# A change to a kernel

A Trainium2 kernel in Tile for eight cores. Each change is traced through the code before it is run; then its result is given, and at the end why.

## The reference

~~~python
import numpy as np
import jax
import jax.numpy as jnp
def _softmax(x, axis=-1):
    return jax.nn.softmax(x, axis=axis)
def _gelu(x):
    return jax.nn.gelu(x, approximate=True)
def _silu(x):
    return jax.nn.silu(x)
def _sigmoid(x):
    return jax.nn.sigmoid(x)
def _layernorm(x, axis=-1, eps=1e-5):
    m = jnp.mean(x, axis=axis, keepdims=True)
    v = jnp.var(x, axis=axis, keepdims=True)
    return (x - m) / jnp.sqrt(v + eps)
def _scatter_add(tgt, idx, src, axis=0):
    return tgt.at[idx].add(src)
def _segment_sum(src, seg, n):
    return jax.ops.segment_sum(src, seg, n)
kernel_name = 'mk_rec_standalone_d1_rec_572006'
def setup_float32(seed: int = 0):
    np.random.seed(seed)
    _w = jnp.asarray
    def _rec_inputs():
        import jax
        import jax.numpy as jnp
        _rk = jax.random.key(0)
        r_x = -0.000520686 + 1.00062 * jax.random.normal(jax.random.fold_in(_rk, 1), (1024, 512), jnp.float32)
        return r_x
    r_x = _rec_inputs()
    def _L0_rec_setup():
        import jax, jax.numpy as jnp
        import numpy as np
        FEATURE_SIZE = 512
        MODEL_SIZE = 512
        EMBEDDING_SIZE = 64
        BATCH = 4096
        key = jax.random.key(0)
        k_x, k_w, k_lw, k_lb = jax.random.split(key, 4)
        x = jax.random.normal(k_x, (BATCH, FEATURE_SIZE), dtype=jnp.float32)
        weight = jax.random.uniform(k_w, (EMBEDDING_SIZE, FEATURE_SIZE, MODEL_SIZE), dtype=jnp.float32)
        bound = 1.0 / np.sqrt(FEATURE_SIZE)
        lin_w = jax.random.uniform(k_lw, (MODEL_SIZE, FEATURE_SIZE), dtype=jnp.float32, minval=-bound, maxval=bound)
        lin_b = jax.random.uniform(k_lb, (MODEL_SIZE,), dtype=jnp.float32, minval=-bound, maxval=bound)
        return {'x': x, 'weight': weight, 'lin_w': lin_w, 'lin_b': lin_b}
    _L0_rec_all = _L0_rec_setup()
    _L0_rec_in = {k: v for k, v in _L0_rec_all.items() if k in ('weight', 'lin_w', 'lin_b', )}
    del _L0_rec_all
    return {
        "r_x": r_x,
        "L0_rec_weight": _L0_rec_in["weight"],
        "L0_rec_lin_w": _L0_rec_in["lin_w"],
        "L0_rec_lin_b": _L0_rec_in["lin_b"],
    }
def reference_float32(r_x, L0_rec_weight, L0_rec_lin_w, L0_rec_lin_b):
    import jax
    import jax.numpy as jnp
    def _L0_rec_ref(x, weight, lin_w, lin_b):
        import jax, jax.numpy as jnp
        import numpy as np
        FEATURE_SIZE = 512
        MODEL_SIZE = 512
        EMBEDDING_SIZE = 64
        BATCH = 4096
        out_lin = x @ lin_w.T + lin_b
        xv = jnp.einsum('bf,efm->bem', x, weight)
        zp = jnp.einsum('bf,efm->bem', jnp.square(x), jnp.square(weight))
        interaction = 0.5 * jnp.sum(jnp.square(xv) - zp, axis=1)
        return out_lin + interaction
    y = _L0_rec_ref(r_x, L0_rec_weight, L0_rec_lin_w, L0_rec_lin_b)
    return y
def setup_inputs():
    return {k: jnp.asarray(v).astype(jnp.bfloat16) for k, v in setup_float32(0).items()}
def reference(**inputs):
    out = reference_float32(**{k: v.astype(jnp.float32) for k, v in inputs.items()})
    return jax.tree.map(lambda v: v.astype(jnp.bfloat16), out)
~~~

## The kernel

This version passes the check below.

~~~python
from concourse import mybir
from concourse.masks import make_identity
BF = mybir.dt.bfloat16
F32 = mybir.dt.float32
ALU = mybir.AluOpType
ACTF = mybir.ActivationFunctionType
ENG = mybir.EngineType
M = 64
E = 64
NB = 8
EC = 8
NC = E // EC
WP = ((4, 5), (6, 7))
POOL_W = (1, 2, 3, 4)
POOL_SQ = (1, 2, 3)
ACT_W = (0, 4, 5, 6, 7)
DVE_W = (0, 5, 6, 7)
def input_shard_spec():
    ax = ("core_a", "core_b", "hbm")
    return {
        "L0_rec_weight": (None, None, ax),
        "L0_rec_lin_w": (ax, None),
        "L0_rec_lin_b": (ax,),
    }
def kernel(tc, ins, outs):
    nc = tc.nc
    x, w, lw, lb = (ins[k] for k in ("r_x", "L0_rec_weight", "L0_rec_lin_w", "L0_rec_lin_b"))
    out = outs[0]
    with (
        tc.sbuf_pool(name="const", bufs=1) as cp,
        tc.sbuf_pool(name="work", bufs=4) as wp,
        tc.sbuf_pool(name="squares", bufs=16) as sp,
        tc.sbuf_pool(name="mid", bufs=8) as mp,
        tc.sbuf_pool(name="w2", bufs=2) as qp,
        tc.sbuf_pool(name="held", bufs=4) as hp,
        tc.psum_pool(name="ps", bufs=7) as pp,
        tc.psum_pool(name="ps1", bufs=1) as pp1,
    ):
        ident = cp.tile([128, 128], BF, name="ident")
        half = cp.tile([128, 128], BF, name="half")
        zt = cp.tile([128, 256], BF, name="zt")
        xb = [cp.tile([128, 512], BF, name=f"xb{t}") for t in range(NB)]
        wt = [cp.tile([128, EC, 4, M], BF, name=f"wt{k}") for k in range(NC)]
        tw = [[cp.tile([128, EC, 2, M], BF, name=f"tw{g}_{i}") for i in range(4)] for g in range(len(WP))]
        lwn = cp.tile([M, 512], BF, name="lwn")
        bias = cp.tile([128, M], BF, name="bias")
        xT = [cp.tile([128, 4, 128], BF, name=f"xT{t}") for t in range(NB)]
        x2T = [cp.tile([128, 4, 128], BF, name=f"x2T{t}") for t in range(NB)]
        sx = [[cp.tile([128, 2, 128], BF, name=f"sx{i}_{j}") for j in range(4)] for i in range(NB // 2)]
        lwT = cp.tile([128, 4, M], BF, name="lwT")
        s2 = cp.tile([128, 4, M], BF, name="s2")
        wacc = cp.tile([128, 4 * M], F32, name="wacc")
        waccp = cp.tile([128, 4 * M], F32, name="waccp")
        sq0 = [cp.tile([128, EC, M], BF, name=f"sq0_{t}") for t in range(NB)]
        qd = [cp.tile([128, EC, M], BF, name=f"qd{i}") for i in range(3)]
        accb = cp.tile([128, 4, M], BF, name="accb")
        r2 = cp.tile([128, NB, M], F32, name="r2")
        res = cp.tile([128, NB, M], BF, name="res")
        every = cp.tile([128, NB, 8, M], BF, name="every")
        lz = pp1.tile([128, NB, M], F32, name="lz")
        tiny = cp.tile([128, 1], F32, name="tiny")
        V = nc.vector
        xv = x.rearrange("(t p) f -> t p f", p=128)
        def load_w(k, a, b):
            nc.sync.dma_start(
                out=wt[k][:, a:b].rearrange("p e c m -> p e (c m)"),
                in_=w[k * EC + a:k * EC + b].rearrange("e (p c) m -> p e (c m)", c=4),
            )
        def load_x(t):
            nc.sync.dma_start(out=xb[t][:], in_=xv[t])
        V.memset(zt[:], 0.0)
        with tc.manual_schedule(engines={ENG.SP}):
            load_x(0)
            load_w(0, 0, 2)
            load_w(0, 2, 4)
            load_x(1)
            load_w(0, 4, 8)
            for t in range(2, NB):
                load_x(t)
            for k in range(1, NC):
                load_w(k, 0, EC)
        make_identity(nc, ident[:])
        nc.gpsimd.tensor_scalar_mul(half[:], ident[:], 0.5)
        clk = {"pe": 11800.0, "dve": 11800.0, "act": 11800.0}
        chains = []
        later = []
        room = [450.0]
        LAT = 200.0
        DEP = 127.0
        def push(ops, ready=None, gate=None, prio=5):
            chains.append([clk["pe"] if ready is None else ready, list(ops), gate, prio])
        def dve_now(cost, ready, fn):
            run_dve(ready)
            fn()
            clk["dve"] = max(clk["dve"], ready) + cost
            return clk["dve"]
        def act_now(cost, ready, fn):
            run_act(ready)
            fn()
            clk["act"] = max(clk["act"], ready) + cost
            return clk["act"]
        def run_dve(until):
            while chains:
                ok = [ch for ch in chains if ch[2] is None or ch[2]()]
                if not ok:
                    return
                hit = [ch for ch in ok if ch[0] <= clk["dve"]]
                ch = min(hit, key=lambda c: c[3]) if hit else min(ok, key=lambda c: c[0])
                start = max(clk["dve"], ch[0])
                if start >= until:
                    return
                cost, fn = ch[1].pop(0)
                fn()
                clk["dve"] = start + cost
                ch[0] = clk["dve"] + DEP
                if not ch[1]:
                    chains.remove(ch)
        def run_act(until):
            while True:
                it = min(later, key=lambda c: c[0]) if later else None
                start = max(clk["act"], it[0]) if it else until
                if start < until:
                    later.remove(it)
                    clk["act"] = start + it[1]
                    it[2](clk["act"])
                elif not (until - clk["act"] > room[0] and until < 1e8 and act_extra()):
                    return
        def tick(dt):
            clk["pe"] += dt
            run_act(clk["pe"])
            run_dve(clk["pe"])
        def drain():
            while later or chains:
                n = len(later) + sum(len(c[1]) for c in chains)
                run_act(1e9)
                run_dve(1e9)
                assert n > len(later) + sum(len(c[1]) for c in chains)
        def transpose_x(t):
            ps = pp.tile([128, 512], F32, name="mm")
            pt = ps[:].bitcast(BF)[:, 0:512].rearrange("p (c b) -> p c b", c=4)
            for c in range(4):
                nc.tensor.transpose(pt[:, c], xb[t][:].rearrange("b (p c) -> b c p", c=4)[:, c, :], ident[:])
            if t == 0:
                V.tensor_copy(xT[t][:, 0:2], pt[:, 0:2])
                nc.scalar.copy(xT[t][:, 2:4], pt[:, 2:4])
            else:
                V.tensor_copy(xT[t][:], pt)
        pend = {t: [] for t in range(NB)}
        seen = set()
        def mms(t, k, dst, a=0, b=EC):
            for c in range(4):
                nc.tensor.matmul(dst, xT[t][:, c, :], wt[k][:, a:b, c, :], start=c == 0, stop=c == 3)
        done = [0] * NB
        quad = {}
        run = []
        ran = []
        def quad_ap(t):
            return qd[t % 3][:]
        def add_square(t, ap, ready):
            p = pend[t]
            p.append(ap)
            if t == NB - 2 and t in seen:
                prev = run[-1] if run else quad_ap(t)
                def more(prev=prev):
                    V.tensor_add(nxt[:], prev, ap)
                nxt = mp.tile([128, EC, M], BF, name="s")
                run.append(nxt[:])
                n = len(run)
                push(
                    [(335, lambda: (more(), ran.append(n)))], ready + LAT,
                    lambda: done[t] == 1 and len(ran) == n - 1, 1,
                )
                return
            if len(p) < 4:
                return
            s = [None, None, None]
            def pair(i):
                def f():
                    s[i] = mp.tile([128, EC, M], BF, name="s")
                    V.tensor_add(s[i][:], p[2 * i], p[2 * i + 1])
                return f
            def both():
                if t in quad:
                    s[2] = mp.tile([128, EC, M], BF, name="s")
                else:
                    quad[t] = s[2] = qd[t % 3]
                V.tensor_add(s[2][:], s[0][:], s[1][:])
                done[t] += 1
            pend[t] = []
            ops = [(335, pair(0)), (335, pair(1)), (335, both)]
            if t in seen:
                push(ops + final_ops(t, s), ready + LAT)
            elif t == NB - 1:
                push(ops + [(202, lambda: V.tensor_add(accb[:], s[2][:, 0:4], s[2][:, 4:8]))], ready + LAT)
            else:
                push(ops, ready + LAT)
            seen.add(t)
        def square(t, src, ready, cost=478):
            sq = sp.tile([128, EC, M], BF, name="sq")
            end = act_now(cost, ready, lambda: nc.scalar.activation(sq[:], src, ACTF.Square))
            add_square(t, sq[:], end)
        def std(t, k):
            ps = pp.tile([128, EC, M], F32, name="mm")
            mms(t, k, ps[:])
            square(t, ps[:], clk["pe"] + 1052 + LAT)
        def sums_x(i, eng):
            a1, a2 = xT[2 * i], xT[2 * i + 1]
            S1, S2, S3, S4 = sx[i]
            return [
                (202, lambda: eng.tensor_add(S1[:], a2[:, 0:2], a2[:, 2:4])),
                (202, lambda: eng.tensor_sub(S3[:], a1[:, 0:2], a2[:, 0:2])),
                (202, lambda: eng.tensor_sub(S2[:], S1[:], a1[:, 0:2])),
                (202, lambda: eng.tensor_sub(S4[:], a1[:, 2:4], S2[:])),
            ]
        def sums_w(g):
            ka, kb = WP[g]
            T1, T2, T3, T4 = tw[g]
            b1, b2 = wt[ka], wt[kb]
            return [
                (602, lambda: V.tensor_sub(T1[:], b2[:, :, 0:2], b1[:, :, 0:2])),
                (602, lambda: V.tensor_sub(T3[:], b2[:, :, 2:4], b2[:, :, 0:2])),
                (602, lambda: V.tensor_sub(T2[:], b2[:, :, 2:4], T1[:])),
                (602, lambda: V.tensor_sub(T4[:], b1[:, :, 2:4], T2[:])),
            ]
        def block(i, on_step):
            t1, t2 = 2 * i, 2 * i + 1
            S1, S2, S3, S4 = sx[i]
            st = [{} for _ in WP]
            def bank(g, nm):
                st[g][nm] = pp.tile([128, EC, M], F32, name="mm")
            def prod(g, nm, lhs, lc, rhs, rc, first):
                ps = st[g][nm]
                for c in range(2):
                    nc.tensor.matmul(
                        ps[:], lhs[:, lc + c, :], rhs[:, :, rc + c, :], start=first and c == 0, stop=c == 1,
                        skip_group_check=True,
                    )
            def snap(g, bk, nm):
                st[g][nm] = mp.tile([128, EC, M], F32, name="snap")
                st[g][nm + "t"] = act_now(
                    478, clk["pe"] + 526 + LAT, lambda: nc.scalar.copy(st[g][nm][:], st[g][bk][:])
                )
            def combine(g, bk, nm, t):
                c = mp.tile([128, EC, M], BF, name="cm")
                end = dve_now(
                    602, max(st[g][nm + "t"], clk["pe"]) + LAT,
                    lambda: V.tensor_add(c[:], st[g][bk][:], st[g][nm][:]),
                )
                def sq_of(e):
                    sq = sp.tile([128, EC, M], BF, name="sq")
                    nc.scalar.activation(sq[:], c[:], ACTF.Square)
                    add_square(t, sq[:], e)
                later.append([end + LAT, 520, sq_of])
            late = []
            def step():
                tick(526)
                for f in late:
                    f()
                late.clear()
                on_step()
            G = range(len(WP))
            for g in G:
                bank(g, "A")
                prod(g, "A", xT[t1], 0, wt[WP[g][0]], 0, True)
                snap(g, "A", "a")
                step()
            for g in G:
                bank(g, "B")
                prod(g, "B", S3, 0, tw[g][2], 0, True)
                step()
            for g in G:
                prod(g, "A", S2, 0, tw[g][1], 0, False)
                snap(g, "A", "b")
                step()
            bank(0, "C")
            prod(0, "C", xT[t1], 2, wt[WP[0][0]], 2, True)
            step()
            late.append(lambda: combine(0, "C", "a", t1))
            for g in G:
                prod(g, "A", S1, 0, tw[g][0], 0, False)
                snap(g, "A", "u")
                step()
            bank(1, "C")
            prod(1, "C", xT[t1], 2, wt[WP[1][0]], 2, True)
            late.append(lambda: combine(0, "B", "u", t2))
            step()
            for g in G:
                prod(g, "A", S4, 0, wt[WP[g][1]], 2, False)
                square(t1, st[g]["A"][:], clk["pe"] + 526 + LAT)
                late.append((lambda: combine(1, "B", "u", t2)) if g == 0 else (lambda: combine(1, "C", "a", t1)))
                step()
            for g in G:
                prod(g, "B", xT[t2], 2, tw[g][3], 0, False)
                late.append(lambda g=g: combine(g, "B", "b", t2))
                step()
        def wsum_ops(k, q, eng, wa, first):
            h = qp.tile([128, 4, 4 * M], BF, name="wh" + ("v" if eng is V else "p"))
            h2 = qp.tile([128, 2, 4 * M], BF, name="wh2" + ("v" if eng is V else "p"))
            ops = [
                (602, lambda: eng.tensor_add(h[:], q[0][:], q[1][:])),
                (335, lambda: eng.tensor_add(h2[:], h[:, 0:2], h[:, 2:4])),
            ]
            if first:
                return ops + [(335, lambda: eng.tensor_add(wa[:], h2[:, 0], h2[:, 1]))]
            h3 = qp.tile([128, 4 * M], BF, name="wh3" + ("v" if eng is V else "p"))
            return ops + [
                (202, lambda: eng.tensor_add(h3[:], h2[:, 0], h2[:, 1])),
                (335, lambda: eng.tensor_add(wa[:], wa[:], h3[:])),
            ]
        def pool_wsq(k):
            wk = wt[k][:].rearrange("p e c m -> p e (c m)")
            q = [wp.tile([128, 4, 4 * M], BF, name="wqp") for _ in range(2)]
            for j in range(2):
                nc.gpsimd.tensor_mul(q[j][:], wk[:, 4 * j:4 * j + 4], wk[:, 4 * j:4 * j + 4])
            pool_sum(k, q)
        def pool_sum(k, q):
            for _, f in wsum_ops(k, q, nc.gpsimd, waccp, k == POOL_W[0]):
                f()
        act_q = [(k, j) for k in ACT_W for j in range(2)]
        wsd = [0]
        held = {}
        def act_extra():
            if not act_q or clk["act"] < (15500 if act_q[0][0] else 13500) + 1600 * act_q[0][0]:
                return False
            k, j = act_q.pop(0)
            if j == 0:
                act_extra.q = [(hp if k in POOL_W else wp).tile([128, 4, 4 * M], BF, name="wq") for _ in range(2)]
            wk = wt[k][:].rearrange("p e c m -> p e (c m)")
            nc.scalar.activation(act_extra.q[j][:], wk[:, 4 * j:4 * j + 4], ACTF.Square)
            clk["act"] += 947
            end = clk["act"]
            if j == 1 and k in DVE_W:
                ops = wsum_ops(k, act_extra.q, V, wacc, k == DVE_W[0])
                ops[-1] = (335, lambda f=ops[-1][1]: (f(), wsd.__setitem__(0, wsd[0] + 1)))
                n = DVE_W.index(k)
                push(ops, end + LAT, lambda: wsd[0] == n)
            elif j == 1:
                held[k] = act_extra.q
            return True
        def final_ops(t, s):
            r = {}
            def eight():
                r["e"] = mp.tile([128, EC, M], BF, name="s")
                V.tensor_add(r["e"][:], s[2][:], quad[t][:])
            def halves():
                r["h"] = wp.tile([128, 4, M], BF, name="h")
                V.tensor_add(r["h"][:], r["e"][:, 0:4], r["e"][:, 4:8])
            def red():
                r["r"] = wp.tile([128, M], F32, name="r")
                V.tensor_reduce(
                    r["r"][:], r["h"][:].rearrange("p e m -> p m e"), axis=mybir.AxisListType.X, op=ALU.add
                )
            def scale():
                V.scalar_tensor_tensor(
                    out=r2[:, t], in0=r["r"][:], scalar=0.5, in1=bias[:], op0=ALU.mult, op1=ALU.add
                )
                done[t] += 1
            return [(335, eight), (202, halves), (335, red), (135, scale)]
        ov = out.rearrange("(t p) n -> p t n", p=128)
        def send(cc, sem, a, b):
            ev = every[:, a:b]
            cc.remote_dma_broadcast_einops(ev, res[:, a:b], remote_sem=sem, repeat="R p t f -> S p t R f")
            cc.wait_inc(sem, 16, acquire=[ev])
            nc.sync.dma_start(out=ov[:, a:b, :], in_=ev.rearrange("p t r m -> p t (r m)"))
        def finish(cc, sem, a, b):
            V.tensor_add(res[:, a:b], r2[:, a:b], lz[:, a:b])
            send(cc, sem, a, b)
        with tc.manual_schedule(engines={ENG.PE, ENG.Activation, ENG.DVE, ENG.Pool}):
            nc.scalar.activation(tiny[:], zt[:, 0:1], ACTF.Square)
            nc.scalar.dma_start(out=lwn[:], in_=lw[:, :])
            nc.scalar.dma_start(out=bias[:], in_=lb[None, :].to_broadcast([128, M]))
            def warm(n):
                for _ in range(n):
                    nc.tensor.matmul(
                        lz[:].rearrange("p t m -> p (t m)")[:, 0:256], zt[:, 0:128], zt[:], start=True, stop=True
                    )
            warm(9)
            transpose_x(0)
            for t in range(NB):
                ps = pp.tile([128, EC, M], F32, name="mm")
                if t == 0:
                    warm(2)
                    mms(t, 0, ps[:, 0:2], 0, 2)
                    mms(t, 0, ps[:, 2:4], 2, 4)
                    transpose_x(1)
                    mms(t, 0, ps[:, 4:8], 4, 8)
                else:
                    for u in {1: (2,), 2: (3, 4)}.get(t, (t + 2,)):
                        if u < NB:
                            transpose_x(u)
                    mms(t, 0, ps[:])
                end = act_now(
                    478, clk["pe"] + 1700 + LAT,
                    lambda: nc.scalar.activation(sq0[t][:], ps[:], ACTF.Square),
                )
                if t < NB - 1:
                    add_square(t, sq0[t][:], end)
                if t == 3:
                    push(sums_x(0, V))
                tick((2100, 2000, 1300)[min(t, 2)])
                nc.gpsimd.tensor_mul(x2T[t][:], xT[t][:], xT[t][:])
            psl = pp.tile([128, 512], F32, name="mm")
            pl = psl[:].bitcast(BF)[:, 0:4 * M].rearrange("p (c m) -> p c m", c=4)
            for c in range(4):
                nc.tensor.transpose(
                    pl[:, c], lwn[:].rearrange("m (p c) -> m c p", c=4)[:, c, :], ident[0:M, 0:M]
                )
            V.tensor_copy(lwT[:], pl)
            for k in POOL_SQ:
                pool_wsq(k)
                for _, f in sums_x(POOL_SQ.index(k) + 1, nc.gpsimd):
                    f()
            def nothing():
                pass
            with tc.collective(replica_groups=[list(range(8))], shared_outs=[every[:]], sems=4) as cc:
                for i in range(NB // 2):
                    t1, t2 = 2 * i, 2 * i + 1
                    if i < 3:
                        for k in (1, 2, 3):
                            for t in (t1, t2):
                                std(t, k)
                                if i == 0 and k == 1:
                                    push(sums_w(t), (23500, 26800)[t])
                                tick(1052)
                        if i == 1:
                            for k in POOL_W[3:]:
                                pool_sum(k, held.pop(k))
                        if i == 2:
                            wsm = qp.tile([128, 4 * M], F32, name="wsm")
                            push([
                                (335, lambda: V.tensor_add(wsm[:], wacc[:], waccp[:])),
                                (202, lambda: V.tensor_scalar_mul(s2[:].rearrange("p c m -> p (c m)"), wsm[:], -0.5)),
                            ], clk["pe"] + 2500, lambda: wsd[0] == len(DVE_W))
                        room[0] = 900.0
                        block(i, nothing)
                        room[0] = 450.0
                        continue
                    count = [0]
                    def skinny():
                        u = count[0]
                        count[0] += 1
                        if u >= NB:
                            return
                        clk["pe"] += 264
                        for c in range(4):
                            nc.tensor.matmul(lz[:, u], xT[u][:, c, :], lwT[:, c, :], start=c == 0, stop=False)
                        for c in range(4):
                            nc.tensor.matmul(lz[:, u], x2T[u][:, c, :], s2[:, c, :], start=False, stop=c == 3)
                    def send_part(sem, a, b):
                        assert all(d == 3 for d in done[a:b]), done
                        finish(cc, cc.sems[sem], a, b)
                    def on_step():
                        skinny()
                        if count[0] == 5:
                            push([(290, lambda: send_part(0, 0, 4))], clk["pe"] + 300, lambda: min(done[0:4]) == 3)
                        if count[0] == 8:
                            push([(203, lambda: send_part(1, 4, 6))], clk["pe"] + 300, lambda: min(done[4:6]) == 3)
                    block(i, on_step)
                    for k in (1, 2, 3):
                        std(t1, k)
                        tick(1052)
                    fin_b = pp.tile([128, 512], F32, name="mm")
                    fin = [fin_b[:, M * j:M * j + M] for j in range(2)]
                    pre = wp.tile([128, 2, M], F32, name="pre")
                    push([(203, lambda: V.tensor_add(
                        pre[:], lz[:, t1:NB], bias[:].unsqueeze(1).to_broadcast([128, 2, M])
                    ))])
                    h6 = wp.tile([128, 4, M], BF, name="h")
                    push(
                        [(202, lambda: V.tensor_add(h6[:], run[3][:, 0:4], run[3][:, 4:8]))],
                        clk["pe"] + 1300, lambda: len(ran) == 4, 1,
                    )
                    def fin_sum(j, parts):
                        for n, p in enumerate(parts):
                            nc.tensor.matmul(fin[j], half[:], p, start=n == 0, stop=n == len(parts) - 1)
                    s01 = mp.tile([128, EC, M], BF, name="s")
                    h01 = wp.tile([128, 4, M], BF, name="h")
                    sq = [sp.tile([128, EC, M], BF, name="sq") for _ in range(3)]
                    for k in (1, 2):
                        ps = pp.tile([128, EC, M], F32, name="mm")
                        mms(t2, k, ps[:])
                        end = act_now(
                            478, clk["pe"] + 1052 + LAT,
                            lambda: nc.scalar.activation(sq[k - 1][:], ps[:], ACTF.Square),
                        )
                        if k == 1:
                            push([
                                (335, lambda: V.tensor_add(s01[:], sq0[t2][:], sq[0][:])),
                                (202, lambda: V.tensor_add(h01[:], s01[:, 0:4], s01[:, 4:8])),
                            ], end + LAT, None, 2)
                        tick(1052)
                    drain()
                    for a in (0, 4):
                        ps = pp.tile([128, EC, M], F32, name="mm")
                        mms(t2, 3, ps[:, a:a + 4], a, a + 4)
                        nc.scalar.activation(sq[2][:, a:a + 4], ps[:, a:a + 4], ACTF.Square)
                        if a == 0:
                            fin_sum(0, [h6[:, e] for e in range(4)])
                            V.tensor_add(res[:, t1], pre[:, 0], fin[0])
                            send(cc, cc.sems[2], t1, t2)
                    parts = [accb[:, e] for e in range(4)] + [sq[1][:, e] for e in range(8)]
                    parts += [h01[:, e] for e in range(4)] + [sq[2][:, e] for e in range(8)]
                    fin_sum(1, parts)
                    V.tensor_add(res[:, t2], pre[:, 1], fin[1])
                    send(cc, cc.sems[3], t2, NB)
~~~

## The check

Each version is built for the chip and then run in the instruction-level simulator with its race detector on. The run must end, and the outputs must be finite and agree with the reference within bounds. A version can fail by a data race, a semaphore race, a deadlock, NaN or inf, wrong values, a read of memory that it has not written, or a refusal by the build. The simulator fills memory that was never written with NaN and refuses most reads of bytes that still belong to an earlier tile. Tile gives a tile its slot at its first write; tiles of one tag take their slots in the order in which the code first writes them, while other ready work may be reordered; a deadlock over slots is found when the kernel is built.

## Change 1, to the kernel above

~~~diff
--- before.py
+++ after.py
@@ -10,11 +10,11 @@
 NB = 8
 EC = 8
 NC = E // EC
-WP = ((4, 5), (6, 7))
-POOL_W = (1, 2, 3, 4)
-POOL_SQ = (1, 2, 3)
-ACT_W = (0, 4, 5, 6, 7)
-DVE_W = (0, 5, 6, 7)
+WP = ((4, 5), (6, 7), (2, 3))
+POOL_W = (4, 5, 6, 7)
+POOL_SQ = (4, 5, 6, 7)
+ACT_W = (0, 1, 2, 3)
+DVE_W = (0, 1, 2, 3)
 def input_shard_spec():
     ax = ("core_a", "core_b", "hbm")
     return {
@@ -31,8 +31,9 @@
         tc.sbuf_pool(name="work", bufs=4) as wp,
         tc.sbuf_pool(name="squares", bufs=16) as sp,
         tc.sbuf_pool(name="mid", bufs=8) as mp,
+        tc.sbuf_pool(name="mid2", bufs=6) as mp2,
         tc.sbuf_pool(name="w2", bufs=2) as qp,
-        tc.sbuf_pool(name="held", bufs=4) as hp,
+        tc.sbuf_pool(name="held", bufs=2) as hp,
         tc.psum_pool(name="ps", bufs=7) as pp,
         tc.psum_pool(name="ps1", bufs=1) as pp1,
     ):
@@ -222,7 +223,7 @@
                 (602, lambda: V.tensor_sub(T2[:], b2[:, :, 2:4], T1[:])),
                 (602, lambda: V.tensor_sub(T4[:], b1[:, :, 2:4], T2[:])),
             ]
-        def block(i, on_step):
+        def block(i, on_step, single=False):
             t1, t2 = 2 * i, 2 * i + 1
             S1, S2, S3, S4 = sx[i]
             st = [{} for _ in WP]
@@ -236,12 +237,12 @@
                         skip_group_check=True,
                     )
             def snap(g, bk, nm):
-                st[g][nm] = mp.tile([128, EC, M], F32, name="snap")
+                st[g][nm] = mp2.tile([128, EC, M], F32, name="snap")
                 st[g][nm + "t"] = act_now(
                     478, clk["pe"] + 526 + LAT, lambda: nc.scalar.copy(st[g][nm][:], st[g][bk][:])
                 )
             def combine(g, bk, nm, t):
-                c = mp.tile([128, EC, M], BF, name="cm")
+                c = mp2.tile([128, EC, M], BF, name="cm")
                 end = dve_now(
                     602, max(st[g][nm + "t"], clk["pe"]) + LAT,
                     lambda: V.tensor_add(c[:], st[g][bk][:], st[g][nm][:]),
@@ -258,7 +259,37 @@
                     f()
                 late.clear()
                 on_step()
-            G = range(len(WP))
+            if single:
+                g, (ka, kb) = 2, WP[2]
+                for b in "ABC":
+                    bank(g, b)
+                prod(g, "A", xT[t1], 0, wt[ka], 0, True)
+                snap(g, "A", "a")
+                step()
+                std(t1, 1)
+                tick(1052)
+                prod(g, "A", S2, 0, tw[g][1], 0, False)
+                snap(g, "A", "b")
+                step()
+                prod(g, "B", S3, 0, tw[g][2], 0, True)
+                step()
+                prod(g, "C", xT[t1], 2, wt[ka], 2, True)
+                late.append(lambda: combine(g, "C", "a", t1))
+                step()
+                prod(g, "A", S1, 0, tw[g][0], 0, False)
+                snap(g, "A", "u")
+                step()
+                std(t2, 1)
+                tick(1052)
+                combine(g, "B", "u", t2)
+                prod(g, "A", S4, 0, wt[kb], 2, False)
+                square(t1, st[g]["A"][:], clk["pe"] + 526 + LAT)
+                step()
+                prod(g, "B", xT[t2], 2, tw[g][3], 0, False)
+                late.append(lambda: combine(g, "B", "b", t2))
+                step()
+                return
+            G = range(2)
             for g in G:
                 bank(g, "A")
                 prod(g, "A", xT[t1], 0, wt[WP[g][0]], 0, True)
@@ -317,10 +348,9 @@
             for _, f in wsum_ops(k, q, nc.gpsimd, waccp, k == POOL_W[0]):
                 f()
         act_q = [(k, j) for k in ACT_W for j in range(2)]
-        wsd = [0]
-        held = {}
+        wsd = [0, 0]
         def act_extra():
-            if not act_q or clk["act"] < (15500 if act_q[0][0] else 13500) + 1600 * act_q[0][0]:
+            if not act_q or clk["act"] < (15600 if act_q[0][0] else 13500) + 1600 * act_q[0][0]:
                 return False
             k, j = act_q.pop(0)
             if j == 0:
@@ -335,7 +365,8 @@
                 n = DVE_W.index(k)
                 push(ops, end + LAT, lambda: wsd[0] == n)
             elif j == 1:
-                held[k] = act_extra.q
+                pool_sum(k, act_extra.q)
+                wsd[1] += 1
             return True
         def final_ops(t, s):
             r = {}
@@ -397,6 +428,7 @@
                     add_square(t, sq0[t][:], end)
                 if t == 3:
                     push(sums_x(0, V))
+                    push(sums_w(2), 20400, None, 1)
                 tick((2100, 2000, 1300)[min(t, 2)])
                 nc.gpsimd.tensor_mul(x2T[t][:], xT[t][:], xT[t][:])
             psl = pp.tile([128, 512], F32, name="mm")
@@ -408,29 +440,26 @@
             V.tensor_copy(lwT[:], pl)
             for k in POOL_SQ:
                 pool_wsq(k)
-                for _, f in sums_x(POOL_SQ.index(k) + 1, nc.gpsimd):
-                    f()
+                if POOL_SQ.index(k) < 3:
+                    for _, f in sums_x(POOL_SQ.index(k) + 1, nc.gpsimd):
+                        f()
             def nothing():
                 pass
             with tc.collective(replica_groups=[list(range(8))], shared_outs=[every[:]], sems=4) as cc:
                 for i in range(NB // 2):
                     t1, t2 = 2 * i, 2 * i + 1
                     if i < 3:
-                        for k in (1, 2, 3):
-                            for t in (t1, t2):
-                                std(t, k)
-                                if i == 0 and k == 1:
-                                    push(sums_w(t), (23500, 26800)[t])
-                                tick(1052)
-                        if i == 1:
-                            for k in POOL_W[3:]:
-                                pool_sum(k, held.pop(k))
+                        if i == 0:
+                            push(sums_w(0), 23500, None, 2)
+                            push(sums_w(1), 26800, None, 2)
+                        room[0] = 150.0
+                        block(i, nothing, True)
                         if i == 2:
                             wsm = qp.tile([128, 4 * M], F32, name="wsm")
                             push([
                                 (335, lambda: V.tensor_add(wsm[:], wacc[:], waccp[:])),
                                 (202, lambda: V.tensor_scalar_mul(s2[:].rearrange("p c m -> p (c m)"), wsm[:], -0.5)),
-                            ], clk["pe"] + 2500, lambda: wsd[0] == len(DVE_W))
+                            ], clk["pe"] + 2500, lambda: wsd == [len(DVE_W), len(POOL_W) - len(POOL_SQ)])
                         room[0] = 900.0
                         block(i, nothing)
                         room[0] = 450.0
@@ -490,10 +519,10 @@
                             ], end + LAT, None, 2)
                         tick(1052)
                     drain()
-                    for a in (0, 4):
+                    for a, b in ((0, 6), (6, 8)):
                         ps = pp.tile([128, EC, M], F32, name="mm")
-                        mms(t2, 3, ps[:, a:a + 4], a, a + 4)
-                        nc.scalar.activation(sq[2][:, a:a + 4], ps[:, a:a + 4], ACTF.Square)
+                        mms(t2, 3, ps[:, a:b], a, b)
+                        nc.scalar.activation(sq[2][:, a:b], ps[:, a:b], ACTF.Square)
                         if a == 0:
                             fin_sum(0, [h6[:, e] for e in range(4)])
                             V.tensor_add(res[:, t1], pre[:, 0], fin[0])
~~~

### Trace

1. Hunks, in order.
 - Constants: a third pair `(2, 3)` in `WP`. The weight-square lists become Pool 4..7, and ACT/DVE 0..3.
 - Pools: new `mid2` (6 bufs); `held` goes from 4 to 2.
 - `block` gains `single`; the tags `snap` and `cm` move to `mp2`.
 - The single path uses group 2, PSUM banks A, B, C, two `std` calls, and returns.
 - `wsd` becomes `[0, 0]`, `held` is dropped, and the threshold for k>0 is 15600.
 - `sums_w(2)` is pushed at t==3 with ready 20400.
 - The Pool loop has four weights, with `sums_x` for the first three only.
 - The main loop drops six `std` calls per pair for `block(i, nothing, True)`; the wsm gate changes.
 - The tail splits 6+2 instead of 4+4.

2. Space. Const holds 118400 bytes plus `tiny`, with `tw` now 12 x 2048 = 24576. `work` is 21504, `squares` 16384, `mid` (`s` only) 8192, `mid2` 6 x (2048+1024) = 18432, `w2` 16384, and `held` at most 4096. The sum is about 203400, against about 208 KiB usable per the Trainium skill's SBUF page. The earlier version needed about 205400, so this one shrinks. PSUM is 7+1 banks, unchanged.

3. Which lists reach which code? `k in POOL_W` is never true for k in 0..3, so `hp` hands out no tile and every `wq` comes from `wp`. `elif j == 1` is dead, so `wsd[1]` stays 0. The gate `wsd == [len(DVE_W), len(POOL_W) - len(POOL_SQ)]` is `[4, 0]` and can be met. `waccp` is first written at k==4 by `if first`, and `wacc` at k==0. All eight weights are summed once.

4. Coverage of products per t for i<3: k=0 in the first loop, k=1 by `std`, 2 and 3 by the single block, 4..7 by the full block. Squares before the full block: t1 gets sq0, std, A, C+a; t2 gets sq0, std, B+u, B+b. Four each, so `len(p) < 4` falls through once, and the full block supplies the second four. `done` reaches 3.

5. Algebra of the single block. a = A11·B11; b = a+S2T2; u = b+S1T1; A then adds S4·`wt[kb]` upper half; C+a; B=S3T3, B+u; then B += xT[t2] upper half·T4, plus b. These are the full block's products. `combine(g, "B", "u", t2)` is emitted before the second product into B. The late lambdas capture g=2, never rebound before `return`. Each bank has one `start=True`, its first matmul, so no `first_mm` clears another group.

6. Is `tw[2]` written, in program order, before the matmuls read it? The emission depends on the clocks. PE goes 11800, 13900, 15900, 17200, ..., 23700 after t=7. DVE: k=0's first add at 16272, then `sums_x(0)` interleaved, finishing at 18733. `sums_w(2)`: T1 starts at 20400 and ends at 21002. k=1's first add runs to 21604, T3 to 22206, a 335 op to 22541, T2 to 23143, a 202 op to 23345. T4 starts at 23345 < 23700, so it is emitted in the tick of t=7. All four precede the single block.

7. Are `tw[0]` and `tw[1]` ready for `block(0)`, which starts at PE 29486? `sums_w(0)`, ready 23500: T1 at 23947, T3 at 24884, T2 at 26088, T4 at 27025 (inside the run before combine C+a). `sums_w(1)`: T1 at 28229, T3 at 29033. The combines then push DVE to 30839. T2 is emitted in the tick ending at 31064, T4 in the tick ending at 32116. The full block reads `tw[1][2]` after 31064 (T3, emitted), `tw[1][1]` after 32116 (T2, emitted), T1 and T4 later still. Margins are about two steps, but the Python clocks are deterministic.

8. `wq` slots, 4. k=0 and k=1 take them. k=2's first square is emitted at t=5, and k=0's reader went out at 16272. k=3's squares are emitted in the A-S1 snap of single(0); k=1's reader went out at 21002. Every reader precedes the reuse, so ACT cannot wait on a later DVE instruction.

9. Can the DVE backlog fill `sq` (16)? At the end of block(0), PE 36850 and DVE about 38134, 14 have been created and t=0's first quad has read 3, leaving 11 live. single(1) adds one before the t=1 quad and t=0 final chains resume and free six. The peak is about 12.

10. `snap` with 6 slots: the full block holds exactly a0, a1, b0, b1, u0, u1. The last combine runs inside the last `step()`, so all readers are emitted before the next block's first snap. `cm` with 6 slots: combines come at about 600 apart, and `run_act` has emitted several of their squares before the block ends; about four remain, drained before single's first combine. PSUM: six banks of a full block, or A, std, B, C, std in the single one. The three early `bank` calls cost nothing, since a slot comes at first write.

11. `qd[t % 3]`: t=3 overwrites what t=0's `eight` reads. Among hits of equal priority `min` takes the oldest chain, and two older chains alternate because each op outlasts DEP 127. So t=0's fourth op is emitted before t=3's third. The same holds for t=4/1, 5/2, 6/3, 7/4.

12. Is `s2` written before `skinny` reads it in block(3)? k=3's last op goes out in single(1), near 38469, so `wsd[0]` is 4. The wsm chain is pushed at PE 55786, ready 58286. DVE load per pair is about 11500 against 13150 of PE time, with roughly 3000 of older work ahead, and the full block's first seven steps carry no combine. Emission falls near 59000 to 61000, and the first read comes after 63676. This is an estimate with some 3 µs of slack.

13. Pool: wsq(4), sums_x 1, wsq(5), sums_x 2, wsq(6), sums_x 3, wsq(7), all SBUF, all traced before the blocks. `sums_x(0)` stays on DVE.

14. Tail: 6 x 64 = 384 columns and then 128, each in one bank. `sq[2][:, 0:6]` and `[:, 6:8]` together cover the eight slices `fin_sum(1, ...)` reads. The second tile is read only where written.

15. Precision: two more weight chunks in three of the four batch pairs pass through bf16 T and S sums. The same rounding already covered four of eight chunks, so the growth is modest; the bound is not printed.

16. Weighing: no certain fault was found. The riskiest access is the full block's read of `tw[1][1]`, closed by `push(sums_w(1), 26800, None, 2)` being drained in the tick to 31064. Next come the `s2` read and the accuracy, both with slack. The forecast is a pass.

Verdict before the run: it passes the check (chance of passing: 82 in 100).

### Result

The version passed the check.

## Why change 1 passed

A near version read memory that it had not written, or went out of bounds:

~~~text
concourse.bass_interp.WorkerFailure: Worker process crashed during simulation: 1 (exit code 1), 2 (exit code 1), 3 (exit code 1), 4 (exit code 1), 5 (exit code 1), 6 (exit code 1), 7 (exit code 1), 8 (exit code 1)
Worker 1 raised RuntimeError: Attempt to read data for sbuf tensor s2_187 (id: 72) accessed memory that's uninitialized
(The other workers' errors are in this exception's `raised`, and on stderr.)
~~~

From that version to this one:

~~~diff
--- before.py
+++ after.py
@@ -13,6 +13,6 @@
 WP = ((4, 5), (6, 7), (2, 3))
 POOL_W = (4, 5, 6, 7)
-POOL_SQ = (4, 5, 6)
-ACT_W = (0, 1, 2, 3, 7)
+POOL_SQ = (4, 5, 6, 7)
+ACT_W = (0, 1, 2, 3)
 DVE_W = (0, 1, 2, 3)
 def input_shard_spec():
@@ -441,6 +441,7 @@
             for k in POOL_SQ:
                 pool_wsq(k)
-                for _, f in sums_x(POOL_SQ.index(k) + 1, nc.gpsimd):
-                    f()
+                if POOL_SQ.index(k) < 3:
+                    for _, f in sums_x(POOL_SQ.index(k) + 1, nc.gpsimd):
+                        f()
             def nothing():
                 pass
@@ -452,4 +453,5 @@
                             push(sums_w(0), 23500, None, 2)
                             push(sums_w(1), 26800, None, 2)
+                        room[0] = 150.0
                         block(i, nothing, True)
                         if i == 2:
~~~

The easiest place to break is `s2`. Its write is a `push` gated on `lambda: wsd == [len(DVE_W), len(POOL_W) - len(POOL_SQ)]`. `skinny` emits the matmuls that read `s2` on a PE-clock schedule and never asks whether that write has been emitted. The deciding rule, from the code and the message, is that the gate must open early enough in emission order.

In the near version `ACT_W` ends in 7 and `POOL_SQ` lacks it, so the gate is `[4, 1]`. It waits for `pool_sum(7, …)`, which only `act_extra` can call, last in its queue and only when ACT shows a gap above `room[0]`. That was 450 in the single blocks, whose own ACT work is 4428 of 5786, and 900 in the full ones, where it is 6944 of 7364. The message names `s2_187` as uninitialized.

Here Pool squares all of 4..7 in straight-line code, so the gate is `[4, 0]`. With `room[0] = 150.0`, the gaps of 374 and 153 in `block(0, nothing, True)` take both k=3 squares; at 450 only one would fit there by the `snap` of "u". `wsd[0]` can then reach 4 before block 3. Which change alone would suffice was not run.

On a chip. No chip run of this version is shown, and a pass in the simulator leaves that open.

The trace in hindsight. The forecast was right. Steps 3 and 12 decided it: the gate is `[4, 0]`, and `s2` should precede the first `skinny` at 63676. Step 12's emission time is an estimate; the run settles it, and with it the accuracy doubt of step 15.

Step 8, "k=3's squares are emitted in the A-S1 snap", is half false: the first goes out in the tick to PE 26856 (gap 374 above 150), the second in that snap (gap 153).

Step 9, "14 have been created", is false: 14 is the total of both blocks, and the squares of the last two combines, ready at 37326 or later, are still pending at PE 36850. At most 12 exist, so its conclusion stands. Its "free six" is also miscounted: the t=1 quad reads three `sq` tiles and the t=0 final chain four, which makes seven.

Step 16 ranked `tw[1][1]` above `s2`, the operand that failed nearby.

To carry over. When work is emitted by modelled idle gaps and a gate counts it, check that the gaps and thresholds really let every counted item out before the ungated reader is emitted. Treat a count served last in the queue as the first suspect.
